# A change to a kernel

A Trainium2 kernel in raw Bass. Each change is traced through the code before it is run; then its result is given, and at the end why.

## The inputs

The reference program's inputs, by name, type and shape:

~~~text
x: float32 [50000, 128]
src: int32 [25000]
dst: int32 [25000]
edge_attr_64: float32 [25000, 64]
L0_gnn_W: float32 [128, 128]
L0_gnn_b: float32 [128]
L1_gnn_w1: float32 [320, 128]
L1_gnn_b1: float32 [128]
L1_gnn_w2: float32 [128, 128]
L1_gnn_b2: float32 [128]
L1_gnn_wg: float32 [320, 128]
L1_gnn_bg: float32 [128]
L1_gnn_wu: float32 [256, 128]
L1_gnn_bu: float32 [128]
~~~

## The kernel

This version passes the check below. Parts that the changes do not touch are left out, as marked.

~~~python
import numpy as np
import concourse.bass as bass
from concourse import mybir
from contextlib import ExitStack
F32, I32, F16, BF16 = mybir.dt.float32, mybir.dt.int32, mybir.dt.float16, mybir.dt.bfloat16
ALU, ACT = mybir.AluOpType, mybir.ActivationFunctionType
def gnn_kernel(nc, x, src, dst, edge_attr, W, b, w1, b1, w2, b2, wg, bg, wu, bu, out):
    P = 128
    N, D = x.shape
    E = src.shape[0]
    DE = edge_attr.shape[1]
    K = P - 2
    GT = 4
    T_REAL = -(-E // K)
    T = -(-T_REAL // (2 * GT)) * 2 * GT
    G = T // GT
    STEPS = G // 2
    R = 5
    RSTEPS = G // R
    assert RSTEPS * R == G
    SLOTS = T * P
    LAST_ROWS = E - (T_REAL - 1) * K
    NODE_GROUP = GT * P
    NG = -(-N // NODE_GROUP)
    NG_LAST_P = (N - (NG - 1) * NODE_GROUP) // GT
    PAIRS = NG // 2
    assert NG % 2 == 0 and 2 * STEPS == PAIRS + 1 and (N - (NG - 1) * NODE_GROUP) % GT == 0
    HI = -(-N // P)
    HC = -(-HI // P)
    NO_KEY = 65535.0
    SKIP = 70000.0
    FAR = 1.0e6
    EPS = 1e-5
    C1_TILES = T_REAL - P
    def dram(name, shape, dt):
        return nc.dram_tensor(name, shape, dt, kind="Internal").ap()
    key_rows = dram("key_rows", (T, P), F32)
    node_tab = dram("node_tab", (HI * P, 2), F32)
    src_feat = dram("src_feat", (SLOTS, D), F32)
    messages = dram("messages", (SLOTS, D), F32)
    x1_tab = dram("x1_tab", (SLOTS + N, D), F32)
    def slots_of(tab, g):
        return tab[bass.ds(g * (GT * P), GT * P), :].rearrange("(t s) d -> s t d", s=P)
    def nodes_of(tab, g, base=0, parts=P):
        return tab[bass.ds(g * NODE_GROUP + base, parts * GT), :].rearrange("(p j) d -> p (j d)", j=GT)
    ctx = ExitStack()
    with ctx:
        def sb(name, shape, dt=F32):
            return ctx.enter_context(nc.sbuf_tensor(name, shape, dt))
        def sem(name):
            return ctx.enter_context(nc.semaphore(name))
        bank = [ctx.enter_context(nc.psum_tensor(f"bank{i}", [P, 512], F32)) for i in range(8)]
        ident = sb("ident", [P, P])
        before = sb("before", [P, P])
# ... lines 55 to 76 left out
        QK, QS, QD, QB, QF, QL = range(6)
# ... lines 78 to 88 left out
        firstlast = sb("firstlast", [P, T, 2])
        valid, tmp_c = sb("valid", [P, T]), sb("tmp_c", [P, T])
        idx_src, idx_dst = sb("idx_src", [P, T], I32), sb("idx_dst", [P, T], I32)
        idx_out, idx_x1 = sb("idx_out", [P, T], I32), sb("idx_x1", [P, T], I32)
        rdst, weight0, weight1 = sb("rdst", [P, T]), sb("weight0", [P, T]), sb("weight1", [P, T])
# ... lines 94 to 97 left out
        tab = tab_flat[:, :].rearrange("p (a h) -> p a h", a=9)
        tab_i = sb("tab_i", [P, HI], I32)
        tab_out = sb("tab_out", [P, HC, P, 2])
        part = sb("part", [P, 2, T])
# ... lines 102 to 112 left out
        room = sb("room", [P, 38 * GT * D])
        taken = [0, 0]
        def view(area, slots, *shape):
            lo = taken[area]
            taken[area] += slots
            assert taken[area] <= 38
            v_ = room[:, lo * GT * D:(lo + slots) * GT * D]
            if shape[0] == "rows":
                return v_.rearrange("p (u e) -> p u e", u=slots)
            if shape[0] == "tiles":
                return v_.rearrange("p (t d) -> p t d", d=D)
            return v_.rearrange("p (u t d) -> p u t d", u=slots, t=GT)
        xs, axs = view(0, 2, "groups"), view(0, 2, "groups")
        tabs = sb("tabs", [P, 2, GT, 2])
        ids_h, ids_a, ids_c = (sb(f"ids_{n}", [P, 2, GT], I32) for n in "hac")
        ids_b, ids_d = (sb(f"ids_{n}", [P, R, GT], I32) for n in "bd")
        flw = sb("flw", [P, 2, GT, 2])
        PT = 2 * GT
        nx, nz, nx1, nh, nz2, nout = ([view(0, 2, "tiles") for _ in range(2)] for _ in range(6))
        nx1T = [view(0, 2, "rows") for _ in range(2)]
        class Norm:
            def __init__(self, name, n):
                self.st = sb(name + "_st", [P, n, 6])
                self.tmp = sb(name + "_tmp", [P, 4, n])
                self.mean, self.var, self.mhalf, self.rstd = (sb(name + t, [P, n]) for t in ("_mean", "_var", "_mhalf", "_rstd"))
        shift_n = sb("shift_n", [P, 2 * PT])
        norm_n, norm_e = Norm("norm_n", 2 * PT), Norm("norm_e", R * GT)
        sN = {n: sem("n_" + n) for n in ("z1", "norm", "x1", "T", "Tev", "O", "h", "z2", "out")}
        sN_x, sN_x1st, sN_outst = ([sem(f"n_{n}_{q}") for q in range(2)] for n in ("x", "x1st", "outst"))
        sH_xs, sH_st = ([sem(f"h_{n}{u}") for u in range(2)] for n in ("xs", "st"))
        s_hids = sem("h_ids")
        sA = {n: sem("a_" + n) for n in ("ids", "flw", "part", "partev")}
        sA_xs, sA_tab = ([sem(f"a_{n}{u}") for u in range(2)] for n in ("xs", "tab"))
        s_carry0, s_carry1, s_cst0, s_cst1, s_cpe0, s_cpe1 = (sem(n) for n in ("s_carry0", "s_carry1", "s_cst0", "s_cst1", "s_cpe0", "s_cpe1"))
        AT = (0, 1, 0, 1, 2)
        bx1, bz, bh = view(1, R, "groups"), view(1, R, "groups"), view(1, R, "groups")
        baT = view(1, 3, "rows")
        bS, bxs = view(1, R, "groups"), view(1, R, "groups")
        bkey, bxd = view(1, R, "rows"), view(1, R, "groups")
        sB = {n: sem("b_" + n) for n in ("ids", "S", "A", "Aev", "O", "h", "z", "x1")}
        sB_xs, sB_key, sB_xd, sB_st = ([sem(f"b_{n}{u}") for u in range(R)] for n in ("xs", "key", "xd", "st"))
# ... lines 154 to 161 left out
        sC_xs, sC_xd, sC_ea, sC_st = ([sem(f"c_{n}{u}") for u in range(2)] for n in ("xs", "xd", "ea", "st"))
# ... lines 163 to 166 left out
        block = ctx.enter_context(nc.Block())
        def steps(eng, body, count=STEPS):
            body(0)
            with eng.Fori(1, count - 1) as s:
                body(s)
            body(count - 1)
        assert STEPS % 2 == 1 and PAIRS == 2 * STEPS - 1
        HALF = STEPS // 2
        def steps_h(eng, body):
            body(0, 0, 0)
            body(1, 0, 1)
            body(2, 1, 0)
            with eng.Fori(1, HALF) as i:
                body(i * 2 + 1, i, 1)
                body(i * 2 + 2, i + 1, 0)
        def steps_a(eng, body):
            body(0, HALF, 1)
            body(1, HALF + 1, 0)
            body(2, HALF + 1, 1)
            with eng.Fori(1, HALF - 1) as i:
                body(i * 2 + 1, i + HALF + 1, 0)
                body(i * 2 + 2, i + HALF + 1, 1)
            body(STEPS - 2, 2 * HALF, 0)
            body(STEPS - 1, 2 * HALF, 1)
        def first(s):
            return isinstance(s, int) and s == 0
        def before_pair(k, n):
            return isinstance(k, int) and k < n
        def free(eng, semaphore, g, back):
            if not (isinstance(g, int) and g < back):
                eng.wait_ge(semaphore, g - back + 1)
        def back3(u):
            return next(d for d in range(1, R + 1) if AT[(u - d) % R] == AT[u])
        class Chain:
            def __init__(self, eng, semaphore, share=0):
                self.eng, self.semaphore, self.share, self.base, self.used = eng, semaphore, share, 0, 0
            def begin(self, s):
                self.base, self.used = s * self.share, 0
            def link(self, ins, beside=None, n=0):
                self.used += 1
                ins.then_inc(self.semaphore, 1)
                if beside is not None:
                    beside(n)
                self.eng.wait_ge(self.semaphore, self.base + self.used)
            def end(self):
                assert self.used <= self.share, self.used
                if self.used < self.share:
                    self.eng.sem_inc(self.semaphore, self.share - self.used)
        def inv_sqrt(chain, y, v_, mhalf, tmp, beside=None, n=0):
            nc.vector.tensor_scalar(mhalf, v_, -0.5, None, ALU.mult)
            chain.link(nc.vector.tensor_scalar(y.bitcast(I32), v_.bitcast(I32), -0.5, float(0x5F3759DF), ALU.mult, ALU.add), beside, n)
            for i in range(3):
                chain.link(nc.vector.tensor_tensor(tmp, y, y, ALU.mult), beside, n + 3 * i + 1)
                chain.link(nc.vector.tensor_tensor(tmp, tmp, mhalf, ALU.mult), beside, n + 3 * i + 2)
                chain.link(nc.vector.scalar_tensor_tensor(y, tmp, 1.5, y, ALU.add, ALU.mult), beside, n + 3 * i + 3)
        @block.vector
        def _(v):
# ... lines 224 to 321 left out
            def sums(nm, lo, hi, beside=lambda i: None):
                tmp, st = nm.tmp, nm.st
                nc.vector.tensor_tensor(tmp[:, 0, lo:hi], st[:, lo:hi, 1], st[:, lo:hi, 4], ALU.add)
                nc.vector.tensor_tensor(tmp[:, 1, lo:hi], st[:, lo:hi, 1], st[:, lo:hi, 4], ALU.subtract)
                chain.link(nc.vector.tensor_tensor(tmp[:, 2, lo:hi], st[:, lo:hi, 2], st[:, lo:hi, 5], ALU.add), beside, 0)
                nc.vector.tensor_scalar(nm.mean[:, lo:hi], tmp[:, 0, lo:hi], 0.5, None, ALU.mult)
                chain.link(nc.vector.scalar_tensor_tensor(tmp[:, 3, lo:hi], tmp[:, 1, lo:hi], D / 4.0, tmp[:, 1, lo:hi], ALU.mult, ALU.mult), beside, 1)
                chain.link(nc.vector.tensor_tensor(tmp[:, 3, lo:hi], tmp[:, 3, lo:hi], tmp[:, 2, lo:hi], ALU.add), beside, 2)
                chain.link(nc.vector.tensor_scalar(nm.var[:, lo:hi], tmp[:, 3, lo:hi], 1.0 / D, EPS, ALU.mult, ALU.add), beside, 3)
                inv_sqrt(chain, nm.rstd[:, lo:hi], nm.var[:, lo:hi], nm.mhalf[:, lo:hi], tmp[:, 0, lo:hi], beside, 4)
            def stats(nm, at, z, n):
                for t in range(n):
                    ins = nc.vector.bn_stats(nm.st[:, at + t, :], z[:, t, :])
                return ins
            def normalize(nm, at, dest, z, n):
                for t in range(n):
                    ins = nc.vector.tensor_scalar(dest[:, t, :], z[:, t, :], nm.mean[:, at + t:at + t + 1],
                                                  nm.rstd[:, at + t:at + t + 1], ALU.subtract, ALU.mult)
                return ins
            def nodes(j, q, here=True, beside=lambda i: None):
                k = j * 2 + q
                there = not before_pair(k, 2)
                if here:
                    v.wait_ge(sN_x[q], 32 * (j + 1))
                    if there:
                        v.wait_ge(sN["x1"], k - 1)
                    nc.vector.tensor_tensor(nz[q], nx[q], plain_h[:, :].unsqueeze(1).to_broadcast([P, PT, D]),
                                            ALU.add).then_inc(sN["z1"], 1)
                if there:
                    v.wait_ge(sN["h"], 2 * (k - 1))
                    if not before_pair(k, 4):
                        v.wait_ge(sN["out"], k - 3)
                    nc.vector.tensor_tensor(nz2[q], nx1[q], nh[q], ALU.add).then_inc(sN["z2"], 1)
                if here:
                    v.wait_ge(sN["z1"], k + 1)
                    last = stats(norm_n, 0, nz[q], PT)
                if there:
                    v.wait_ge(sN["z2"], k - 1)
                    last = stats(norm_n, PT, nz2[q], PT)
                chain.link(last)
                lo, hi = 0 if here else PT, 2 * PT if there else PT
                if not before_pair(k, 1):
                    v.wait_ge(sN["x1"], k if here else PAIRS)
                if not before_pair(k, 3):
                    v.wait_ge(sN["out"], k - 2)
                sums(norm_n, lo, hi, beside)
                nc.vector.scalar_tensor_tensor(shift_n[:, lo:hi], norm_n.mean[:, lo:hi], -1.0, norm_n.rstd[:, lo:hi],
                                               ALU.mult, ALU.mult).then_inc(sN["norm"], 1)
            def hot(s, u, t):
                g = s * 2 + u
                if t == 0 and not first(s):
                    v.wait_ge(s_hot_used, g - 1)
                at = g * GT + t
                nc.vector.tensor_scalar(hot_lo[:, u, t, :], iota_h[:, 0:P], lo_f[:, bass.ds(at, 1)], None, ALU.is_equal)
                ins = nc.vector.tensor_scalar(hot_hi[:, u, t, :], iota_h[:, :], hi_f[:, bass.ds(at, 1)], None, ALU.is_equal)
                if t == GT - 1:
                    ins.then_inc(s_hot, 1)
            chain = Chain(v, sem("s_chain_h"), share=16)
            def step_h(s, j, q):
                def beside(i):
                    if 1 <= i <= 2 * GT:
                        hot(s, (i - 1) // GT, (i - 1) % GT)
                chain.begin(s)
                nodes(j, q, True, beside)
                chain.end()
# ... lines 387 to 413 left out
            chain = Chain(v, sem("s_chain_a"), share=18)
            def step_a(s, j, q):
                chain.begin(s)
                nodes(j, q, not (isinstance(s, int) and s == STEPS - 1))
                for u in range(2):
                    g = s * 2 + u
                    v.wait_ge(sA_tab[u], 64 * (s + 1))
                    if not first(s):
                        v.wait_ge(sA["part"], g - 1)
                    nc.vector.tensor_copy(idx_x1[:, bass.ds(g * GT, GT)], tabs[:, u, :, 1])
                    chain.link(nc.vector.tensor_tensor(weight0[0:K, bass.ds(g * GT, GT)], tabs[0:K, u, :, 0],
                                                       rdst[0:K, bass.ds(g * GT, GT)], ALU.mult))
                    nc.vector.tensor_tensor(flw[:, u, :, :], firstlast[:, bass.ds(g * GT, GT), :],
                                            weight0[:, bass.ds(g * GT, GT)].unsqueeze(2).to_broadcast([P, GT, 2]),
                                            ALU.mult).then_inc(sA["flw"], 1)
                chain.end()
            steps_a(v, step_a)
            chain.begin(STEPS)
            nodes(STEPS, 0, False)
# ... lines 433 to 446 left out
            def select(S, keys, weights, s, u, s_key, s_used, s_out):
                g = s * R + u
                v.wait_ge(s_key[u], 16 * (s + 1))
                free(v, s_used, g, R)
                for t in range(GT):
                    at = g * GT + t
                    ins = nc.vector.tensor_scalar(S[:, u, t, :], keys[:, u, t * P:(t + 1) * P], cols[:, QK, bass.ds(at, 1)],
                                                  weights[:, bass.ds(at, 1)], ALU.is_equal, ALU.mult)
                ins.then_inc(s_out, 1)
            def edge_layer(keys, S, weights, xd, h, z, dest, sem_of, s_key, s_xd, xd_count, s_st, st_count, s_done):
                def residual(s, u):
                    g = s * R + u
                    v.wait_ge(s_xd[u], xd_count * (s + 1))
                    v.wait_ge(sem_of["h"], g + 1)
                    free(v, s_done, g, R)
                    nc.vector.tensor_tensor(z[:, u, :, :], xd[:, u, :, :], h[:, u, :, :], ALU.add).then_inc(sem_of["z"], 1)
                def statistics(s, u):
                    v.wait_ge(sem_of["z"], s * R + u + 1)
                    return stats(norm_e, u * GT, z[:, u, :, :], GT)
# ... lines 466 to 490 left out
            def product_c(g, u, n):
                v.wait_ge(sC["M"], g + 1)
                v.wait_ge(sC["g"], g + 1)
                if n is not None:
                    v.wait_ge(sC_st[u], 16 * n)
                nc.vector.scalar_tensor_tensor(cm[:, u, :, :].rearrange("p t d -> p (t d)"), cg[:, u, :, :].rearrange("p t d -> p (t d)"),
                                               1.0, bank[5][:, :], ALU.add, ALU.mult).then_inc(sC["m"], 1)
            def step_c(s):
                for u in range(2):
                    g = s * 2 + u
                    if not first(s):
                        v.wait_ge(sC["part"], g - 1)
                    nc.vector.tensor_tensor(cfl[:, u, :, :], firstlast[:, bass.ds(g * GT, GT), :],
                                            weight1[:, bass.ds(g * GT, GT)].unsqueeze(2).to_broadcast([P, GT, 2]),
# ... lines 505 to 522 left out
        def _(act):
            def turn():
                act.sem_inc(s_act_turn, 1)
            act.wait_ge(s_load, 16 * 15)
            nc.scalar.activation(plain_h[:, :], bias_in[:, B_B, :], ACT.Tanh).then_inc(s_act0, 1)
            def keep_part(g, u, s_part, s_partev, b0):
                act.wait_ge(s_part, g + 1)
                turn()
                nc.scalar.activation(part[:, :, bass.ds(g * GT, GT)].rearrange("p a t -> p t a"),
                                     bank[b0 + u][:, 0:2 * GT].rearrange("p (t a) -> p t a", a=2), ACT.Copy).then_inc(s_partev, 1)
            def nodes(j, q, here=True):
                k = j * 2 + q
                act.wait_ge(sN["norm"], k + 1)
                if here:
                    if not before_pair(k, 2):
                        act.wait_ge(sN_x1st[q], 32 * j)
                    turn()
                    for t in range(PT):
                        ins = nc.scalar.activation(nx1[q][:, t, :], nz[q][:, t, :], ACT.Identity, bias=shift_n[:, t:t + 1],
                                                   scale=norm_n.rstd[:, t:t + 1])
                    ins.then_inc(sN["x1"], 1)
                if not before_pair(k, 2):
                    if not before_pair(k, 4):
                        act.wait_ge(sN_outst[q], 32 * (j - 1))
                    turn()
                    for t in range(PT):
                        ins = nc.scalar.activation(nout[q][:, t, :], nz2[q][:, t, :], ACT.Identity,
                                                   bias=shift_n[:, PT + t:PT + t + 1], scale=norm_n.rstd[:, PT + t:PT + t + 1])
                    ins.then_inc(sN["out"], 1)
                if here:
                    for w in range(2):
                        act.wait_ge(sN["T"], 2 * k + w + 1)
                        if not before_pair(k, 2):
                            act.wait_ge(sN["O"], 2 * k + w - 3)
                        nc.scalar.activation(nx1T[q][:, w, :], bank[w][:, :], ACT.Copy).then_inc(sN["Tev"], 1)
                    if not before_pair(k, 2):
                        act.wait_ge(sN["z2"], k - 1)
                    for w in range(2):
                        act.wait_ge(sN["O"], 2 * k + w + 1)
                        nc.scalar.activation(nh[q][:, w * GT:(w + 1) * GT, :].rearrange("p t d -> p (t d)"), bank[2 + w][:, :],
                                             ACT.Silu).then_inc(sN["h"], 1)
            steps_h(act, lambda s, j, q: nodes(j, q))
            def step_a(s, j, q):
                for u in range(2):
                    if not first(s):
                        keep_part(s * 2 - 2 + u, u, sA["part"], sA["partev"], 4)
                nodes(j, q, not (isinstance(s, int) and s == STEPS - 1))
# ... lines 570 to 573 left out
            def tanh_b(g, u):
                act.wait_ge(sB["O"], g + 1)
                free(act, sB["z"], g, R)
                nc.scalar.activation(bh[:, u, :, :].rearrange("p t d -> p (t d)"), bank[3 + AT[u]][:, :], ACT.Tanh).then_inc(sB["h"], 1)
            def step_b(s):
                for u in range(R):
                    g = s * R + u
                    act.wait_ge(sB["A"], g + 1)
                    free(act, sB["O"], g, back3(u))
                    nc.scalar.activation(baT[:, AT[u], :], bank[AT[u]][:, :], ACT.Copy).then_inc(sB["Aev"], 1)
                    if not (first(s) and u == 0):
                        tanh_b(g - 1, (u - 1) % R)
# ... lines 586 to 590 left out
            def gates_c(g, u):
                early = isinstance(g, int) and g < 2
                act.wait_ge(sC["H"], g + 1)
                if not early:
                    act.wait_ge(sC["M"], g - 1)
                nc.scalar.activation(chT[:, u, :], bank[3][:, :], ACT.Silu, bias=b1c[:, 0:1]).then_inc(sC["h"], 1)
                act.wait_ge(sC["G"], g + 1)
                if not early:
                    act.wait_ge(sC["m"], g - 1)
                nc.scalar.activation(cg[:, u, :, :].rearrange("p t d -> p (t d)"), bank[4][:, :], ACT.Tanh, scale=0.5).then_inc(sC["g"], 1)
            def step_c(s):
                for u in range(2):
                    g = s * 2 + u
                    act.wait_ge(sC["T"], g + 1)
                    if not first(s):
                        act.wait_ge(sC["G"], g - 1)
                    nc.scalar.activation(csT[:, u, :], bank[0][:, :], ACT.Copy).then_inc(sC["sT"], 1)
                    nc.scalar.activation(ceT[:, u, :], bank[2][0:DE, :], ACT.Copy).then_inc(sC["eT"], 1)
                    if not (first(s) and u == 0):
                        gates_c(g - 1, 1 - u)
                    if not first(s):
                        keep_part(g - 2, u, sC["part"], sC["partev"], 6)
# ... lines 613 to 619 left out
            def silu_d(g, u):
                act.wait_ge(sD["O"], g + 1)
                free(act, sD["z"], g, R)
                nc.scalar.activation(dh[:, u, :, :].rearrange("p t d -> p (t d)"), bank[6 + u % 2][:, :], ACT.Silu).then_inc(sD["h"], 1)
            def step_d(s):
                for u in range(R):
                    g = s * R + u
                    free(act, sD["O"], g, back3(u))
                    act.wait_ge(sD["T"], g + 1)
                    nc.scalar.activation(dxT[:, AT[u], :], bank[3 + AT[u]][:, :], ACT.Copy).then_inc(sD["Tev"], 1)
                    act.wait_ge(sD["A"], g + 1)
                    nc.scalar.activation(daT[:, AT[u], :], bank[AT[u]][:, :], ACT.Copy).then_inc(sD["Aev"], 1)
                    if not (first(s) and u == 0):
                        silu_d(g - 1, (u - 1) % R)
# ... lines 634 to 639 left out
        def _(pe):
            mm = nc.tensor.matmul
            def transpose(dest, src_, parts=P):
                return nc.tensor.transpose(dest, src_, ident[0:parts, 0:parts])
# ... lines 644 to 653 left out
            for a in range(2):
                for c in range(2):
                    transpose(bank[2][:, 2 * a + c:2 * a + c + 1], line_ex[0:1, a, c * P:(c + 1) * P], 1)
            mm(bank[3][:, :], ones[0:1, 0:P], line[0:1, 2:4, :].rearrange("o a b -> o (a b)"), start=True, stop=True).then_inc(s_pe0, 1)
            pe.wait_ge(s_chain, mark["rows"])
            for n in range(6):
# ... lines 660 to 664 left out
            def bias_mm(dest, n):
                return mm(dest, onesb[:, :], bias3[:, n, :].unsqueeze(1).to_broadcast([P, GT, D]), start=True, stop=False)
            def tile_at(t):
                return slice(t * P, (t + 1) * P)
            def nodes(j, q):
                k = j * 2 + q
                pe.wait_ge(sN["x1"], k + 1)
                for w in range(2):
                    if not before_pair(k, 1):
                        pe.wait_ge(sN["Tev"], 2 * k + w - 1)
                    for t in range(GT):
                        ins = transpose(bank[w][:, tile_at(t)], nx1[q][:, w * GT + t, :])
                    ins.then_inc(sN["T"], 1)
                for w in range(2):
                    pe.wait_ge(sN["Tev"], 2 * k + w + 1)
                    if not before_pair(k, 1):
                        pe.wait_ge(sN["h"], 2 * k + w - 1)
                    bias_mm(bank[2 + w][:, :], B_BU)
                    for t in range(GT):
                        ins = mm(bank[2 + w][:, tile_at(t)], nx1T[q][:, w, tile_at(t)], wux[:, :], start=False, stop=t == GT - 1)
                    ins.then_inc(sN["O"], 1)
            def step_h(s, j, q):
                nodes(j, q)
                for u in range(2):
                    pe.wait_ge(s_hot, s * 2 + u + 1)
                    for t in range(GT):
                        ins = mm(bank[7][:, 0:HI], hot_lo[0:K, u, t, :], hot_hi[0:K, u, t, :], start=False, stop=False)
                    ins.then_inc(s_hot_used, 1)
            steps_h(pe, step_h)
            mm(bank[7][:, 0:HI], zerosb[:, 0:P], zerosb[:, 0:HI], start=False, stop=True).then_inc(s_pe0, 1)
            pe.wait_ge(s_chain, mark["counts"])
            mm(bank[5][:, 0:HI], before[:, :], tab[:, 0, :], start=True, stop=True)
            mm(bank[6][:, 0:HI], ones[:, 0:P], tab[:, 0, :], start=True, stop=True).then_inc(s_pe0, 1)
            pe.wait_ge(s_chain, mark["tab"])
            for c in range(HC):
                n = min(P, HI - c * P)
                for w, q in enumerate((5, 6)):
                    ins = transpose(bank[4 + w][0:n, c * P:(c + 1) * P], tab[:, q, c * P:c * P + n])
            ins.then_inc(s_pe0, 1)
            pe.wait_ge(s_chain, mark["tabout"])
            def step_a(s, j, q):
                if not (isinstance(s, int) and s == STEPS - 1):
                    nodes(j, q)
                for u in range(2):
                    g = s * 2 + u
                    pe.wait_ge(sA_xs[u], 16 * (s + 1))
                    pe.wait_ge(sA["flw"], g + 1)
                    if not first(s):
                        pe.wait_ge(sA["partev"], g - 1)
                    for t in range(GT):
                        ins = mm(bank[4 + u][:, 2 * t:2 * t + 2], axs[:, u, t, :], flw[:, u, t, :], start=t == 0, stop=t == GT - 1)
                    ins.then_inc(sA["part"], 1)
            steps_a(pe, step_a)
            def carry_mm(s_cpe):
                pe.wait_ge(s_cpe, 1)
                for a in range(2):
                    for c in range(2):
                        ins = transpose(bank[6][:, (2 * a + c) * P:(2 * a + c + 1) * P], carry[:, a, c * P:(c + 1) * P])
                ins.then_inc(s_cpe, 1)
            carry_mm(s_cpe0)
            def out_b(g, u):
                pe.wait_ge(sB["Aev"], g + 1)
                free(pe, sB["h"], g, back3(u))
                o = bank[3 + AT[u]]
                bias_mm(o[:, :], B_B)
                for t in range(GT):
                    ins = mm(o[:, tile_at(t)], baT[:, AT[u], tile_at(t)], WT[:, :], start=False, stop=t == GT - 1)
                ins.then_inc(sB["O"], 1)
            def step_b(s):
                for u in range(R):
                    g = s * R + u
                    pe.wait_ge(sB_xs[u], 16 * (s + 1))
                    pe.wait_ge(sB["S"], g + 1)
                    free(pe, sB["Aev"], g, back3(u))
                    for t in range(GT):
                        ins = mm(bank[AT[u]][:, tile_at(t)], bxs[:, u, t, :], bS[:, u, t, :], start=t == 0, stop=t == GT - 1)
                    ins.then_inc(sB["A"], 1)
                    if not (first(s) and u == 0):
                        out_b(g - 1, (u - 1) % R)
# ... lines 744 to 750 left out
            def transposes_c(s, u):
                g = s * 2 + u
                pe.wait_ge(sC_xd[u], 16 * (s + 1))
                short = isinstance(g, int) and g == G - 1
                pe.wait_ge(sC_ea[u], 16 * (s + 1) + (16 if short else 0))
                pe.wait_ge(sC_xs[u], 64 * (s + 1))
                if not (first(s) and u == 0):
# ... lines 758 to 766 left out
            def messages_c(g, u):
# ... lines 768 to 773 left out
                mm(bank[3][:, :], w1d[:, :], cdT[:, u, :], start=False, stop=False)
                mm(bank[3][:, :], w1e[:, :], ceT[:, u, :], start=False, stop=True).then_inc(sC["H"], 1)
                if later:
                    pe.wait_ge(sC["g"], g)
# ... lines 778 to 790 left out
            def part_c(g, u):
                pe.wait_ge(sC["m"], g + 1)
                pe.wait_ge(sC["cfl"], g + 1)
                if not (isinstance(g, int) and g < 2):
                    pe.wait_ge(sC["partev"], g - 1)
                for t in range(GT):
                    ins = mm(bank[6 + u][:, 2 * t:2 * t + 2], cm[:, u, t, :], cfl[:, u, t, :], start=t == 0, stop=t == GT - 1)
                ins.then_inc(sC["part"], 1)
            def step_c(s):
                for u in range(2):
                    g = s * 2 + u
                    transposes_c(s, u)
                    if not first(s):
                        part_c(g - 2, u)
                    if not (first(s) and u == 0):
                        messages_c(g - 1, 1 - u)
# ... lines 807 to 816 left out
            def out_d(g, u):
                pe.wait_ge(sD["Tev"], g + 1)
                pe.wait_ge(sD["Aev"], g + 1)
                free(pe, sD["h"], g, 2 if u else 1)
                o = bank[6 + u % 2]
                bias_mm(o[:, :], B_BU)
                for t in range(GT):
                    mm(o[:, tile_at(t)], dxT[:, AT[u], tile_at(t)], wux[:, :], start=False, stop=False)
                    ins = mm(o[:, tile_at(t)], daT[:, AT[u], tile_at(t)], wua[:, :], start=False, stop=t == GT - 1)
                ins.then_inc(sD["O"], 1)
# ... lines 827 to 848 left out
        def _(sp):
# ... lines 850 to 871 left out
            def load_nodes(j, q):
                for w in range(2):
                    g = (j * 2 + q) * 2 + w
                    parts = NG_LAST_P if isinstance(g, int) and g == NG - 1 else P
                    sp.dma_start(nx[q][0:parts, w * GT:(w + 1) * GT, :].rearrange("p j d -> p (j d)"),
                                 nodes_of(x, g, 0, parts)).then_inc(sN_x[q], 16)
            def store_nodes(j, q, tile, table, base, s_done):
                for w in range(2):
                    g = (j * 2 + q) * 2 + w
                    parts = NG_LAST_P if isinstance(g, int) and g == NG - 1 else P
                    sp.dma_start(nodes_of(table, g, base, parts),
                                 tile[0:parts, w * GT:(w + 1) * GT, :].rearrange("p j d -> p (j d)")).then_inc(s_done, 16)
            def nodes(j, q, here=True, ahead=True):
                k = j * 2 + q
                if ahead:
                    sp.wait_ge(sN["z1"], k + 1)
                    load_nodes(j + 1, q)
                if here:
                    sp.wait_ge(sN["x1"], k + 1)
                    store_nodes(j, q, nx1[q], x1_tab, SLOTS, sN_x1st[q])
                if not before_pair(k, 2):
                    sp.wait_ge(sN["out"], k - 1)
                    store_nodes(j - 1, q, nout[q], out, 0, sN_outst[q])
            load_nodes(0, 0)
            load_nodes(0, 1)
            def step_h(s, j, q):
                for u in range(2):
                    sp.wait_ge(sH_xs[u], 64 * (s + 1))
                    sp.dma_start(slots_of(src_feat, s * 2 + u), xs[:, u, :, :]).then_inc(sH_st[u], 16)
                nodes(j, q)
            steps_h(sp, step_h)
            sp.wait_ge(s_chain, mark["tabout"])
            full = HC - 1
            sp.dma_start(node_tab[0:full * P * P, :].rearrange("(c p l) w -> p c (l w)", p=P, l=P),
                         tab_out[:, 0:full, :, :].rearrange("p c l w -> p c (l w)")).then_inc(s_tab, 16)
            sp.dma_start(node_tab[full * P * P:HI * P, :].rearrange("(p l) w -> p (l w)", l=P),
                         tab_out[0:HI - full * P, full, :, :].rearrange("p l w -> p (l w)")).then_inc(s_tab, 16)
            for u in range(2):
                sp.wait_ge(sH_st[u], 16 * STEPS)
            def load_a(s, u):
                if not first(s):
                    sp.wait_ge(sA["part"], s * 2 + u - 1)
                sp.dma_start(axs[:, u, :, :], slots_of(src_feat, s * 2 + u)).then_inc(sA_xs[u], 16)
            def step_a(s, j, q):
                end = isinstance(s, int)
                if not (end and s == STEPS - 1):
                    for u in range(2):
                        load_a(s + 1, u)
                nodes(j, q, not (end and s == STEPS - 1), not (end and s >= STEPS - 3))
            for u in range(2):
                load_a(0, u)
            body = step_a
            body(0, HALF, 1)
            body(1, HALF + 1, 0)
            body(2, HALF + 1, 1)
            with sp.Fori(1, HALF - 2) as i:
                body(i * 2 + 1, i + HALF + 1, 0)
# ... lines 929 to 939 left out
            def load_b(s, u):
                g = s * R + u
                free(sp, sB["S"], g, R)
                sp.dma_start(bkey[:, u, :], key_rows[bass.ds(g * GT, GT), :].rearrange("t s -> (t s)").unsqueeze(0)
                             .to_broadcast([P, GT * P])).then_inc(sB_key[u], 16)
                free(sp, sB["A"], g, R)
                sp.dma_start(bxs[:, u, :, :], slots_of(src_feat, g)).then_inc(sB_xs[u], 16)
            def store_b(s, u):
                g = s * R + u
                sp.wait_ge(sB["x1"], g + 1)
                sp.dma_start(slots_of(x1_tab, g), bx1[:, u, :, :]).then_inc(sB_st[u], 16)
            def step_b(s):
                if not (isinstance(s, int) and s == RSTEPS - 1):
                    for u in range(R):
                        load_b(s + 1, u)
                if not first(s):
                    for u in range(R):
                        store_b(s - 1, u)
# ... lines 958 to 964 left out
            def load_c(s, u):
                g = s * 2 + u
                if not first(s):
                    sp.wait_ge(sC["T"], g - 1)
                sp.dma_start(cxd[:, u, :, :], slots_of(x1_tab, g)).then_inc(sC_xd[u], 16)
                at = g * (GT * K)
                if isinstance(g, int) and g == G - 1:
# ... lines 972 to 975 left out
                else:
                    sp.dma_start(cea[0:K, u, :, :],
                                 edge_attr[bass.ds(at, GT * K), :].rearrange("(t i) d -> i t d", i=K)).then_inc(sC_ea[u], 16)
            def store_c(g, u):
                sp.wait_ge(sC["m"], g + 1)
                sp.dma_start(slots_of(messages, g), cm[:, u, :, :]).then_inc(sC_st[u], 16)
            def step_c(s):
                for u in range(2):
                    if not (isinstance(s, int) and s == STEPS - 1):
                        load_c(s + 1, u)
                    if not (first(s) and u == 0):
                        store_c(s * 2 + u - 1, 1 - u)
# ... lines 988 to 1003 left out
            def load_d(s, u):
                g = s * R + u
                free(sp, sD["S"], g, R)
                sp.dma_start(dkey[:, u, :], key_rows[bass.ds(g * GT, GT), :].rearrange("t s -> (t s)").unsqueeze(0)
                             .to_broadcast([P, GT * P])).then_inc(sD_key[u], 16)
                free(sp, sD["A"], g, R)
                sp.dma_start(dms[:, u, :, :], slots_of(messages, g)).then_inc(sD_ms[u], 16)
            def load_residual_d(s, u):
                g = s * R + u
                free(sp, sD["z"], g, R)
                sp.dma_start(dxd[:, u, :, :], slots_of(x1_tab, g)).then_inc(sD_xd[u], 16)
            for u in range(R):
                load_d(0, u)
                load_residual_d(0, u)
            def step_d(s):
                for u in range(R):
                    load_d(s + 1, u)
                for u in range(R):
                    load_residual_d(s + 1, u)
# ... lines 1023 to 1028 left out
        def _(pool):
            nc.gpsimd.iota(iota_i[:, :], pattern=[[1, HI]], base=0, channel_multiplier=0)
            nc.gpsimd.iota(node_i[:, :], pattern=[[P, HI]], base=0, channel_multiplier=1)
            nc.gpsimd.iota(edge_i[:, :, :], pattern=[[P * K, 2], [1, K]], base=0, channel_multiplier=K)
            nc.gpsimd.memset(ones[:, :], 1.0).then_inc(s_mask0, 1)
            pool.wait_ge(s_mask0, 1)
            nc.gpsimd.affine_select(out=ident[:, :], in_=ones[:, 0:P], pattern=[[-1, P]], compare_op=ALU.is_equal,
                                    fill=0.0, base=0, channel_multiplier=1)
            nc.gpsimd.affine_select(out=third_m[:, :], in_=ones[:, 0:3], pattern=[[-1, 3]], compare_op=ALU.is_equal,
                                    fill=0.0, base=0, channel_multiplier=1)
            nc.gpsimd.affine_select(out=before[:, :], in_=ones[:, 0:P], pattern=[[1, P]], compare_op=ALU.is_gt,
                                    fill=0.0, base=0, channel_multiplier=-1).then_inc(s_consts, 1)
            def turn():
                pool.sem_inc(s_pool_turn, 1)
            def take_ids(ids, idx, s, u, s_ids, n=2):
                g = s * n + u
                nc.gpsimd.tensor_copy(ids[:, u, :], idx[:, bass.ds(g * GT, GT)]).then_inc(s_ids, 1)
                pool.wait_ge(s_ids, g + 1)
                turn()
            def gather(dest, table, ids, u, t, s_done):
                nc.gpsimd.indirect_dma_start(dest, None, table, bass.IndirectOffsetOnAxis(ap=ids[:, u, t:t + 1], axis=0)
                                             ).then_inc(s_done, 16)
            pool.wait_ge(s_chain, mark["deg"])
            def step_h(s):
                for u in range(2):
                    if not first(s):
                        pool.wait_ge(sH_st[u], 16 * s)
                        turn()
                    take_ids(ids_h, idx_src, s, u, s_hids)
                    for t in range(GT):
                        gather(xs[:, u, t, :], x[:, :], ids_h, u, t, sH_xs[u])
            steps(pool, step_h)
            pool.wait_ge(s_tab, 32)
            def step_a(s):
                for u in range(2):
                    if not first(s):
                        pool.wait_ge(sA["flw"], s * 2 + u - 1)
                        turn()
                    take_ids(ids_a, idx_src, s, u, sA["ids"])
                    for t in range(GT):
                        gather(tabs[:, u, t, :], node_tab[:, :], ids_a, u, t, sA_tab[u])
            steps(pool, step_a)
            def step_b(s):
                for u in range(R):
                    if not first(s):
                        pool.wait_ge(sB["z"], s * R + u - R + 1)
                        turn()
                    take_ids(ids_b, idx_dst, s, u, sB["ids"], R)
                    for t in range(GT):
                        gather(bxd[:, u, t, :], x[:, :], ids_b, u, t, sB_xd[u])
            steps(pool, step_b, RSTEPS)
            for u in range(R):
                pool.wait_ge(sB_st[u], 16 * RSTEPS)
            for q in range(2):
                pool.wait_ge(sN_x1st[q], 32 * (STEPS - q))
            def step_c(s):
                for u in range(2):
                    if not first(s):
                        pool.wait_ge(sC["T"], s * 2 + u - 1)
                        turn()
                    take_ids(ids_c, idx_x1, s, u, sC["ids"])
                    for t in range(GT):
                        gather(cxs[:, u, t, :], x1_tab[:, :], ids_c, u, t, sC_xs[u])
            steps(pool, step_c)
            for q in range(2):
                pool.wait_ge(sN_outst[q], 32 * (STEPS - q))
            def step_d(s):
                for u in range(R):
                    if not first(s):
                        pool.wait_ge(sD_st[u], 64 * s)
                        turn()
                    take_ids(ids_d, idx_out, s, u, sD["ids"], R)
                    pool.wait_ge(sD["out"], s * R + u + 1)
                    turn()
                    for t in range(GT):
                        nc.gpsimd.indirect_dma_start(out[:, :], bass.IndirectOffsetOnAxis(ap=ids_d[:, u, t:t + 1], axis=0),
                                                     dout[:, u, t, :], None, bounds_check=N - 1, oob_is_err=False
                                                     ).then_inc(sD_st[u], 16)
            steps(pool, step_d, RSTEPS)
_INS = ["x", "src", "dst", "edge_attr_64", "L0_gnn_W", "L0_gnn_b", "L1_gnn_w1", "L1_gnn_b1", "L1_gnn_w2", "L1_gnn_b2",
        "L1_gnn_wg", "L1_gnn_bg", "L1_gnn_wu", "L1_gnn_bu"]
def kernel(**inputs):
# ... lines 1111 to 1114 left out
    for name in _INS:
        a = np.ascontiguousarray(inputs[name])
        arrays[f"in_{name}_dram"] = a
        args.append(nc.dram_tensor(f"in_{name}_dram", a.shape, mybir.dt.from_np(a.dtype), kind="ExternalInput").ap())
    shape = inputs["x"].shape
    args.append(nc.dram_tensor("out_dram", shape, F32, kind="ExternalOutput").ap())
# ... lines 1121 to 1124 left out
~~~

## The check

Each version is built for the chip and then run in the instruction-level simulator with its race detector on. The run must end, and the outputs must be finite and agree with the reference within bounds. A version can fail by a data race, a semaphore race, a deadlock, NaN or inf, wrong values, a read of memory that it has not written, or a refusal by the build. The simulator fills memory that was never written with NaN and refuses most reads of bytes that still belong to an earlier tile.

## Change 1, to the kernel above

~~~diff
--- before.py
+++ after.py
@@ -122,14 +122,16 @@
             if shape[0] == "tiles":
                 return v_.rearrange("p (t d) -> p t d", d=D)
             return v_.rearrange("p (u t d) -> p u t d", u=slots, t=GT)
-        xs, axs = view(0, 2, "groups"), view(0, 2, "groups")
-        tabs = sb("tabs", [P, 2, GT, 2])
-        ids_h, ids_a, ids_c = (sb(f"ids_{n}", [P, 2, GT], I32) for n in "hac")
+        axs = view(0, 4, "groups")
+        tabs = sb("tabs", [P, 4, GT, 2])
+        ids_h, ids_a = (sb(f"ids_{n}", [P, 4, GT], I32) for n in "ha")
+        ids_c = sb("ids_c", [P, 2, GT], I32)
         ids_b, ids_d = (sb(f"ids_{n}", [P, R, GT], I32) for n in "bd")
-        flw = sb("flw", [P, 2, GT, 2])
+        flw = sb("flw", [P, 4, GT, 2])
         PT = 2 * GT
         nx, nz, nx1, nh, nz2, nout = ([view(0, 2, "tiles") for _ in range(2)] for _ in range(6))
         nx1T = [view(0, 2, "rows") for _ in range(2)]
+        xs = view(0, 4, "groups")
         class Norm:
             def __init__(self, name, n):
                 self.st = sb(name + "_st", [P, n, 6])
@@ -139,10 +141,10 @@
         norm_n, norm_e = Norm("norm_n", 2 * PT), Norm("norm_e", R * GT)
         sN = {n: sem("n_" + n) for n in ("z1", "norm", "x1", "T", "Tev", "O", "h", "z2", "out")}
         sN_x, sN_x1st, sN_outst = ([sem(f"n_{n}_{q}") for q in range(2)] for n in ("x", "x1st", "outst"))
-        sH_xs, sH_st = ([sem(f"h_{n}{u}") for u in range(2)] for n in ("xs", "st"))
+        sH_xs, sH_st = ([sem(f"h_{n}{u}") for u in range(4)] for n in ("xs", "st"))
         s_hids = sem("h_ids")
         sA = {n: sem("a_" + n) for n in ("ids", "flw", "part", "partev")}
-        sA_xs, sA_tab = ([sem(f"a_{n}{u}") for u in range(2)] for n in ("xs", "tab"))
+        sA_xs, sA_tab = ([sem(f"a_{n}{u}") for u in range(4)] for n in ("xs", "tab"))
         s_carry0, s_carry1, s_cst0, s_cst1, s_cpe0, s_cpe1 = (sem(n) for n in ("s_carry0", "s_carry1", "s_cst0", "s_cst1", "s_cpe0", "s_cpe1"))
         AT = (0, 1, 0, 1, 2)
         bx1, bz, bh = view(1, R, "groups"), view(1, R, "groups"), view(1, R, "groups")
@@ -179,6 +181,8 @@
             with eng.Fori(1, HALF) as i:
                 body(i * 2 + 1, i, 1)
                 body(i * 2 + 2, i + 1, 0)
+        def turns_a(j, q):
+            return j - HALF - (1 - q)
         def steps_a(eng, body):
             body(0, HALF, 1)
             body(1, HALF + 1, 0)
@@ -417,13 +421,13 @@
                 nodes(j, q, not (isinstance(s, int) and s == STEPS - 1))
                 for u in range(2):
                     g = s * 2 + u
-                    v.wait_ge(sA_tab[u], 64 * (s + 1))
-                    if not first(s):
-                        v.wait_ge(sA["part"], g - 1)
-                    nc.vector.tensor_copy(idx_x1[:, bass.ds(g * GT, GT)], tabs[:, u, :, 1])
-                    chain.link(nc.vector.tensor_tensor(weight0[0:K, bass.ds(g * GT, GT)], tabs[0:K, u, :, 0],
+                    slot = 2 * q + u
+                    v.wait_ge(sA_tab[slot], 64 * (turns_a(j, q) + 1))
+                    free(v, sA["part"], g, 4)
+                    nc.vector.tensor_copy(idx_x1[:, bass.ds(g * GT, GT)], tabs[:, slot, :, 1])
+                    chain.link(nc.vector.tensor_tensor(weight0[0:K, bass.ds(g * GT, GT)], tabs[0:K, slot, :, 0],
                                                        rdst[0:K, bass.ds(g * GT, GT)], ALU.mult))
-                    nc.vector.tensor_tensor(flw[:, u, :, :], firstlast[:, bass.ds(g * GT, GT), :],
+                    nc.vector.tensor_tensor(flw[:, slot, :, :], firstlast[:, bass.ds(g * GT, GT), :],
                                             weight0[:, bass.ds(g * GT, GT)].unsqueeze(2).to_broadcast([P, GT, 2]),
                                             ALU.mult).then_inc(sA["flw"], 1)
                 chain.end()
@@ -541,6 +545,13 @@
                         ins = nc.scalar.activation(nx1[q][:, t, :], nz[q][:, t, :], ACT.Identity, bias=shift_n[:, t:t + 1],
                                                    scale=norm_n.rstd[:, t:t + 1])
                     ins.then_inc(sN["x1"], 1)
+                if not before_pair(k, 1) and not (isinstance(k, int) and k == PAIRS + 1):
+                    if not before_pair(k, 3):
+                        act.wait_ge(sN["z2"], k - 2)
+                    for w in range(2):
+                        act.wait_ge(sN["O"], 2 * k + w - 1)
+                        nc.scalar.activation(nh[1 - q][:, w * GT:(w + 1) * GT, :].rearrange("p t d -> p (t d)"), bank[2 + w][:, :],
+                                             ACT.Silu).then_inc(sN["h"], 1)
                 if not before_pair(k, 2):
                     if not before_pair(k, 4):
                         act.wait_ge(sN_outst[q], 32 * (j - 1))
@@ -555,12 +566,6 @@
                         if not before_pair(k, 2):
                             act.wait_ge(sN["O"], 2 * k + w - 3)
                         nc.scalar.activation(nx1T[q][:, w, :], bank[w][:, :], ACT.Copy).then_inc(sN["Tev"], 1)
-                    if not before_pair(k, 2):
-                        act.wait_ge(sN["z2"], k - 1)
-                    for w in range(2):
-                        act.wait_ge(sN["O"], 2 * k + w + 1)
-                        nc.scalar.activation(nh[q][:, w * GT:(w + 1) * GT, :].rearrange("p t d -> p (t d)"), bank[2 + w][:, :],
-                                             ACT.Silu).then_inc(sN["h"], 1)
             steps_h(act, lambda s, j, q: nodes(j, q))
             def step_a(s, j, q):
                 for u in range(2):
@@ -684,12 +689,12 @@
                         ins = mm(bank[2 + w][:, tile_at(t)], nx1T[q][:, w, tile_at(t)], wux[:, :], start=False, stop=t == GT - 1)
                     ins.then_inc(sN["O"], 1)
             def step_h(s, j, q):
-                nodes(j, q)
                 for u in range(2):
                     pe.wait_ge(s_hot, s * 2 + u + 1)
                     for t in range(GT):
                         ins = mm(bank[7][:, 0:HI], hot_lo[0:K, u, t, :], hot_hi[0:K, u, t, :], start=False, stop=False)
                     ins.then_inc(s_hot_used, 1)
+                nodes(j, q)
             steps_h(pe, step_h)
             mm(bank[7][:, 0:HI], zerosb[:, 0:P], zerosb[:, 0:HI], start=False, stop=True).then_inc(s_pe0, 1)
             pe.wait_ge(s_chain, mark["counts"])
@@ -703,17 +708,18 @@
             ins.then_inc(s_pe0, 1)
             pe.wait_ge(s_chain, mark["tabout"])
             def step_a(s, j, q):
-                if not (isinstance(s, int) and s == STEPS - 1):
-                    nodes(j, q)
                 for u in range(2):
                     g = s * 2 + u
-                    pe.wait_ge(sA_xs[u], 16 * (s + 1))
+                    slot = 2 * q + u
+                    pe.wait_ge(sA_xs[slot], 16 * (turns_a(j, q) + 1))
                     pe.wait_ge(sA["flw"], g + 1)
                     if not first(s):
                         pe.wait_ge(sA["partev"], g - 1)
                     for t in range(GT):
-                        ins = mm(bank[4 + u][:, 2 * t:2 * t + 2], axs[:, u, t, :], flw[:, u, t, :], start=t == 0, stop=t == GT - 1)
+                        ins = mm(bank[4 + u][:, 2 * t:2 * t + 2], axs[:, slot, t, :], flw[:, slot, t, :], start=t == 0, stop=t == GT - 1)
                     ins.then_inc(sA["part"], 1)
+                if not (isinstance(s, int) and s == STEPS - 1):
+                    nodes(j, q)
             steps_a(pe, step_a)
             def carry_mm(s_cpe):
                 pe.wait_ge(s_cpe, 1)
@@ -896,8 +902,9 @@
             load_nodes(0, 1)
             def step_h(s, j, q):
                 for u in range(2):
-                    sp.wait_ge(sH_xs[u], 64 * (s + 1))
-                    sp.dma_start(slots_of(src_feat, s * 2 + u), xs[:, u, :, :]).then_inc(sH_st[u], 16)
+                    slot = 2 * q + u
+                    sp.wait_ge(sH_xs[slot], 64 * (j + 1))
+                    sp.dma_start(slots_of(src_feat, s * 2 + u), xs[:, slot, :, :]).then_inc(sH_st[slot], 16)
                 nodes(j, q)
             steps_h(sp, step_h)
             sp.wait_ge(s_chain, mark["tabout"])
@@ -906,20 +913,20 @@
                          tab_out[:, 0:full, :, :].rearrange("p c l w -> p c (l w)")).then_inc(s_tab, 16)
             sp.dma_start(node_tab[full * P * P:HI * P, :].rearrange("(p l) w -> p (l w)", l=P),
                          tab_out[0:HI - full * P, full, :, :].rearrange("p l w -> p (l w)")).then_inc(s_tab, 16)
-            for u in range(2):
-                sp.wait_ge(sH_st[u], 16 * STEPS)
-            def load_a(s, u):
-                if not first(s):
-                    sp.wait_ge(sA["part"], s * 2 + u - 1)
-                sp.dma_start(axs[:, u, :, :], slots_of(src_feat, s * 2 + u)).then_inc(sA_xs[u], 16)
+            for q in range(2):
+                for u in range(2):
+                    sp.wait_ge(sH_st[2 * q + u], 16 * (HALF + 1 - q))
+            def load_a(s, u, slot):
+                free(sp, sA["part"], s * 2 + u, 4)
+                sp.dma_start(axs[:, slot, :, :], slots_of(src_feat, s * 2 + u)).then_inc(sA_xs[slot], 16)
             def step_a(s, j, q):
                 end = isinstance(s, int)
                 if not (end and s == STEPS - 1):
                     for u in range(2):
-                        load_a(s + 1, u)
+                        load_a(s + 1, u, 2 * (1 - q) + u)
                 nodes(j, q, not (end and s == STEPS - 1), not (end and s >= STEPS - 3))
             for u in range(2):
-                load_a(0, u)
+                load_a(0, u, 2 + u)
             body = step_a
             body(0, HALF, 1)
             body(1, HALF + 1, 0)
@@ -1040,34 +1047,39 @@
                                     fill=0.0, base=0, channel_multiplier=-1).then_inc(s_consts, 1)
             def turn():
                 pool.sem_inc(s_pool_turn, 1)
-            def take_ids(ids, idx, s, u, s_ids, n=2):
+            def take_ids(ids, idx, s, u, s_ids, n=2, slot=None):
                 g = s * n + u
-                nc.gpsimd.tensor_copy(ids[:, u, :], idx[:, bass.ds(g * GT, GT)]).then_inc(s_ids, 1)
+                nc.gpsimd.tensor_copy(ids[:, u if slot is None else slot, :], idx[:, bass.ds(g * GT, GT)]).then_inc(s_ids, 1)
                 pool.wait_ge(s_ids, g + 1)
                 turn()
             def gather(dest, table, ids, u, t, s_done):
                 nc.gpsimd.indirect_dma_start(dest, None, table, bass.IndirectOffsetOnAxis(ap=ids[:, u, t:t + 1], axis=0)
                                              ).then_inc(s_done, 16)
             pool.wait_ge(s_chain, mark["deg"])
-            def step_h(s):
-                for u in range(2):
-                    if not first(s):
-                        pool.wait_ge(sH_st[u], 16 * s)
+            def step_h(s, j, q):
+                for u in range(2):
+                    slot = 2 * q + u
+                    if not before_pair(s, 2):
+                        pool.wait_ge(sH_st[slot], 16 * j)
                         turn()
-                    take_ids(ids_h, idx_src, s, u, s_hids)
+                    take_ids(ids_h, idx_src, s, u, s_hids, 2, slot)
                     for t in range(GT):
-                        gather(xs[:, u, t, :], x[:, :], ids_h, u, t, sH_xs[u])
-            steps(pool, step_h)
+                        gather(xs[:, slot, t, :], x[:, :], ids_h, slot, t, sH_xs[slot])
+            steps_h(pool, step_h)
             pool.wait_ge(s_tab, 32)
-            def step_a(s):
-                for u in range(2):
-                    if not first(s):
-                        pool.wait_ge(sA["flw"], s * 2 + u - 1)
+            def step_a(s, j, q):
+                for u in range(2):
+                    slot = 2 * q + u
+                    if not before_pair(s, 2):
+                        pool.wait_ge(sA["flw"], s * 2 + u - 3)
                         turn()
-                    take_ids(ids_a, idx_src, s, u, sA["ids"])
+                    take_ids(ids_a, idx_src, s, u, sA["ids"], 2, slot)
                     for t in range(GT):
-                        gather(tabs[:, u, t, :], node_tab[:, :], ids_a, u, t, sA_tab[u])
-            steps(pool, step_a)
+                        gather(tabs[:, slot, t, :], node_tab[:, :], ids_a, slot, t, sA_tab[slot])
+            steps_a(pool, step_a)
+            for q in range(2):
+                for u in range(2):
+                    pool.wait_ge(sH_st[2 * q + u], 16 * (HALF + 1 - q))
             def step_b(s):
                 for u in range(R):
                     if not first(s):
~~~

### Trace

1. Hunks in order.
 - Views: `axs` grows to 4 slots, `xs` becomes 4 slots placed after `nx1T`; `tabs`, `flw`, `ids_h`, `ids_a` go to depth 4.
 - Semaphores: `sH_xs`, `sH_st`, `sA_xs`, `sA_tab` become four each.
 - `turns_a` is new.
 - Vector `step_a`: slot `2*q+u`, distance 4.
 - ACT `nodes`: the Silu of a pair moves into the next pair's call, writing `nh[1-q]` from banks 2 and 3.
 - PE: the hot matmuls (bank 7) and the part matmuls (banks 4, 5) go ahead of `nodes`.
 - SP: slots for stores and loads.
 - Pool: slots, `steps_h`/`steps_a`, and four waits before phase B.

2. Space. Area 0 is axs 0-3, nx 4-7, nz 8-11, nx1 12-15, nh 16-19, nz2 20-23, nout 24-27, nx1T 28-31, xs 32-35. That is 36 of 38, so the printed assert holds. The small tensors grow by at most 64 bytes a partition each. Eight semaphores are added; the overall count is partly in left-out lines, but the printed ones are below the 256 on the core, of which some are reserved.

3. Area 1 lies over the same `room`: bx1 0-4, bz 5-9, bh 10-14, baT 15-17, bS 18-22, bxs 23-27, bkey 28-32, bxd 33-37. The moved `xs` now lies under `bkey[:, 4]` (32) and `bxd[:, 0..2]` (33-35). Can phase B write there while a phase-H store still reads? `bkey` is loaded by SP, which earlier waits `sH_st[2 * q + u], 16 * (HALF + 1 - q)`. `bxd` is gathered by Pool, whose `step_b` has no wait on another engine in its first trip; the added Pool loop waits on the same four values. Each store follows `sp.wait_ge(sH_xs[slot], ...)`, so the gathers into xs have landed too.

4. Are those totals reachable? `steps_h` gives (s,j,q) = (0,0,0), (1,0,1), (2,1,0), (3,1,1)..., so j = s//2. STEPS = 2·HALF+1, so q=0 occurs HALF+1 times and q=1 HALF times. At 16 per store the totals are 16(HALF+1) and 16·HALF, exactly the awaited numbers.

5. Pool `step_h`. At s=2 slot 0 is reused after `sH_st[0] >= 16`, the s=0 store. That also covers `ids_h` slot 0, since the store waited for 64 on `sH_xs[0]`. Middle s=2i+1, j=i, q=1: i earlier uses of that slot, wait 16i. SP waits 64(j+1). No two trips of one slot have gathers in flight together, so a count of 64 cannot be filled by later gathers; the one-semaphore-per-slot advice of the Trainium skill's DMA page is met.

6. `turns_a`. s=0: j=HALF, q=1 gives 0. s=1: HALF+1, q=0 gives 0. s=2: HALF+1, q=1 gives 1. Loop i=1: s=3 gives 1, s=4 gives 2. Last s=2·HALF: j=2·HALF, q=1 gives HALF. It is s//2, the number of earlier uses of slots 2/3 (even s) or 0/1 (odd s). SP's initial `load_a(0, u, 2 + u)` and later `2 * (1 - q) + u` choose the same slots.

7. Reuse at distance 4. `free(v, sA["part"], g, 4)` waits g-3, so group g-4's matmul has finished with `flw[slot]`. `load_a` uses the same wait for `axs`. Pool waits `sA["flw"], s * 2 + u - 3` = g-3, and group g-4's flw increment comes after Vector's reads of `tabs[slot]` and after its `sA_tab` wait, which frees `ids_a[slot]`. For s=0,1 (g<4) the waits are skipped; at s=2, g=4 waits for 1. Each slot's increments therefore stay separated.

8. Silu shift: is every pair covered once? Phase H runs k=0..STEPS-1, phase A k=STEPS..PAIRS. Call k does pair k-1 for k=1..PAIRS, so pairs 0..PAIRS-1. `k == PAIRS + 1` is excluded; the Vector's final call is `nodes(STEPS, 0, False)`, that k as an int. The ACT final call is in left-out lines; the matching call is expected there.

9. Silu hazards. Pair k-1 sits in banks 2, 3 after O counts 2k-1 and 2k; the wait is `2 * k + w - 1`. `nh[1-q]` held pair k-3, consumed at z2 count k-2, which is awaited from k=3. PE rewrites bank 2+w for pair k after `sN["h"] >= 2k+w-1`, the Silu of pair k-1. Vector reads nh of pair k-2 after `h >= 2(k-1)`.

10. Did removing the late O wait leave nx1 or nx1T open? ACT rewrites `nx1[q]` at k; PE's transposes of pair k-2 were covered by the ACT wait on T in call k-2, and Vector's nz2 read precedes `norm` k+1. `nx1T[q]` keeps `O >= 2k+w-3`, pair k-2. Banks 0, 1 keep `Tev >= 2k+w-1`. `shift_n` and `rstd` stay guarded by `x1 >= k` and `out >= k-2`.

11. Deadlock question, phase H at k. Vector needs h of pair k-2 and x1 of k-1, both from ACT call k-1. That call's Silu needs O of k-2, which PE makes after Tev from ACT call k-2. PE's hot matmuls at s need only Vector step s, and Vector's `s_hot_used` wait of g-1 needs PE step s-1. PE `nodes(k)` needs h of pair k-1, issued by ACT before its Tev of pair k. Every edge goes back, or forward within one call without a loop. Startup: k=0 skips the Silu, and k=1 takes pair 0.

12. Phase A at s, k=STEPS+s. ACT first evacuates parts of s-1, which PE issues before its nodes of s-1. PE parts of s need partev of those, and flw(s), which follows Vector `nodes(k)`. That needs ACT call k-1 up to its `out`, which does not need PE step s. ACT call k then waits T(k), which PE makes after parts(s); ACT's evacuation for it is already done. SP's load for s+1 waits at most for part group 2s-1, from PE step s-1. No cycle appears.

13. End: ACT at k=PAIRS waits O up to 2·PAIRS, made by PE at step STEPS-2 in `nodes(PAIRS-1)`. Vector's last call needs h = 2·PAIRS, which matches. The last parts still follow all PE nodes, so `sA["part"]` = G still implies the nx1T reads are over before phase B.

14. PE order and PSUM. Hot matmuls still accumulate with `start=False` in bank 7 after the same preamble; its setup is left out, but it stays ahead of them. Banks 4/5 in phase A follow `mark["tabout"]` and flw, as before. The Vector lines between phases are left out and unchanged. Chain use in `step_a` is 15+2=17 of 18.

15. Weighing: no open access was found. The riskiest new one is Pool's `bxd` gather over the moved `xs`, closed by the added `pool.wait_ge(sH_st[2 * q + u], 16 * (HALF + 1 - q))`; next is the late Silu, closed by `z2 >= k-2` and `O >= 2k+w-1`. What doubt remains lies in the left-out lines of the phase joints. The forecast is a pass.

Verdict before the run: it passes the check (chance of passing: 88 in 100).

### Result

The version passed the check.

## Why change 1 passed

A near version failed with a data race:

~~~text
RaceCondition: Single-core race (core 0)
WRITE(room) without proper synchronization with prior op READ(room) which is PE instruction #1257, but this WRITE is only synchronized with PE instructions through #1234. The current op is SDMA packets on SWDGE queue 0 (qPoolDynamic) engines 0,1,2,3,4,5,6,7,8,9,10,11,12,13,14,15 (#400 on engine 0).
Prior Instruction I-4315 :  PE Matmult out=[dt.float32@bank3_set:[[512, 128], [1, 128]]] in=[dt.float32@wux_set:[[128, 128], [1, 128]], dt.float32@room_set+16896:[[19456, 128], [1, 128]]] start_tensor_calc=False stop_tensor_calc=False tile_size=(128, 128) tile_position=(0, 0) 
[cut]
~~~

From that version to this one:

~~~diff
--- before.py
+++ after.py
@@ -123,5 +123,5 @@
                 return v_.rearrange("p (t d) -> p t d", d=D)
             return v_.rearrange("p (u t d) -> p u t d", u=slots, t=GT)
-        xs, axs = view(0, 4, "groups"), view(0, 4, "groups")
+        axs = view(0, 4, "groups")
         tabs = sb("tabs", [P, 4, GT, 2])
         ids_h, ids_a = (sb(f"ids_{n}", [P, 4, GT], I32) for n in "ha")
@@ -132,4 +132,5 @@
         nx, nz, nx1, nh, nz2, nout = ([view(0, 2, "tiles") for _ in range(2)] for _ in range(6))
         nx1T = [view(0, 2, "rows") for _ in range(2)]
+        xs = view(0, 4, "groups")
         class Norm:
             def __init__(self, name, n):
@@ -1077,4 +1078,7 @@
                         gather(tabs[:, slot, t, :], node_tab[:, :], ids_a, slot, t, sA_tab[slot])
             steps_a(pool, step_a)
+            for q in range(2):
+                for u in range(2):
+                    pool.wait_ge(sH_st[2 * q + u], 16 * (HALF + 1 - q))
             def step_b(s):
                 for u in range(R):
~~~

The riskiest spot is Pool's entry into phase B. Its first-trip gathers into `bxd` have no wait of their own on the room's earlier tenants, and `bxd` fills slots 33-37 of `room`.

In the near version `xs` and `axs` took slots 0-7 and pushed `nx1T` to 32-35. The message's read starts at 16896, and 16896 / 512 = slot 33, into bank 3 with `wux`: that is `nx1T[0]`, w = 1. The racing SWDGE write is likely the gather to `bxd[:, 0]`; the message prints no destination. Pool's last wait on another engine in phase A is `sA["flw"]` at G - 4, which does not cover PE's last `nodes`.

Here `xs = view(0, 4, "groups")` comes after `nx1T`, which returns to 28-31, outside `bxd`. `xs` takes 32-35, and the added `pool.wait_ge(sH_st[2 * q + u], 16 * (HALF + 1 - q))` waits for every store that reads it. Slot pairs are used HALF + 1 and HALF times, so the totals are exact. Moving `xs` without that wait: not run. In the first kernel area 0 ended at slot 31, so `bxd` had no earlier tenant.

Rule, from the code and the message: a writer reusing bytes that another engine read last needs a wait covering that reader. The Trainium skill's DMA page adds that a full completion count means the data has landed.

On a chip. No chip run of this version is shown, and a pass in the simulator leaves that open.

The trace in hindsight. Step 3 decided it: it laid area 1 over area 0, found `xs` under `bkey[:, 4]` and `bxd[:, 0..2]`, and closed both with the `sH_st` waits; step 4 confirmed the totals. The near run bears this out: the same overlay with `nx1T` in slots 32-35 races. Step 8 rests partly on a left-out ACT call, and step 14 on the bank 7 preamble. Step 13 says `sA["part"]` = G guards the `nx1T` reads, but the wait before SP's `bkey` loads over slots 28-31 is not printed. The simulator pass settles these doubts for its check only.

To carry over. When buffers in a region shared by two phases grow or move, map each new offset to the later phase's tenant, and check that the engine issuing that tenant's first write is itself ordered after the last reader of the old bytes, for instance by a wait of its own on it or through a chain of waits.
